# Moving one stacked feature copy of the lattice cells to the Pool engine, and splitting the single-convolution matmuls into own and halo parts

A Trainium2 kernel in raw Bass, reviewed for correctness before it was run.

## The reference

~~~python
import numpy as np
import jax
import jax.numpy as jnp
def _softmax(x, axis=-1):
    return jax.nn.softmax(x, axis=axis)
def _gelu(x):
    return jax.nn.gelu(x, approximate=True)
def _silu(x):
    return jax.nn.silu(x)
def _sigmoid(x):
    return jax.nn.sigmoid(x)
def _layernorm(x, axis=-1, eps=1e-05):
    m = jnp.mean(x, axis=axis, keepdims=True)
    v = jnp.var(x, axis=axis, keepdims=True)
    return (x - m) / jnp.sqrt(v + eps)
def _scatter_add(tgt, idx, src, axis=0):
    return tgt.at[idx].add(src)
def _segment_sum(src, seg, n):
    return jax.ops.segment_sum(src, seg, n)
kernel_name = 'mk_conv_preact_d4_conv_nchw16_r2_52a106'
def setup_inputs(seed: int=0):
    np.random.seed(seed)
    _w = jnp.asarray
    def _rec_inputs():
        import jax
        import jax.numpy as jnp
        _gk = jax.random.key(seed)
        x = -0.0005207 + 1.001 * jax.random.normal(jax.random.fold_in(_gk, 1), (8, 16, 64, 64), jnp.float32)
        return x
    x = _rec_inputs()
    def _L0_conv_setup():
        import jax, jax.numpy as jnp
        import numpy as np
        from jax import lax
        NUM_COLS = 4
        NUM_ROWS = 4
        C = 16
        K = 3
        B, H, Wd = (8, 64, 64)
        W_SCALE = 0.05
        def _cell(w, bias, ins):
            if len(ins) < 3:
                pad_shape = (ins[0].shape[0], (3 - len(ins)) * C) + ins[0].shape[2:]
                ins = ins + [jnp.zeros(pad_shape, dtype=ins[0].dtype)]
            x = jnp.concatenate(ins, axis=1)
            y = lax.conv_general_dilated(x, w, window_strides=(1, 1), padding='SAME', dimension_numbers=('NCHW', 'OIHW', 'NCHW'))
            y = jax.nn.relu(y + bias[None, :, None, None])
            right, up, down = jnp.split(y, 3, axis=1)
            return (right, up, down)
        key = jax.random.key(seed)
        k1, k2 = jax.random.split(key, 2)
        x = jax.random.normal(k1, (B, C, H, Wd), dtype=jnp.float32)
        W = jax.random.normal(k2, (NUM_COLS, NUM_ROWS, 3 * C, 3 * C, K, K), dtype=jnp.float32) * W_SCALE
        b = jnp.zeros((NUM_COLS, NUM_ROWS, 3 * C), dtype=jnp.float32)
        return {'input_tensor': x, 'W': W, 'b': b}
    _L0_conv_all = _L0_conv_setup()
    _L0_conv_in = {k: v for k, v in _L0_conv_all.items() if k in ('W', 'b')}
    del _L0_conv_all
    def _L1_conv_setup():
        import jax, jax.numpy as jnp
        import numpy as np
        K_SIZE = 3
        PAD = K_SIZE // 2
        def _diag_L(n, k):
            half = k // 2
            d = np.zeros(n, dtype=np.float32)
            d[:half] = 1.0
            d[n - half:] = 1.0
            if 2 * half < k:
                d[half] = 1.0
            return d
        def _circular_pad(w, H, W, k, p):
            w = jnp.roll(jnp.pad(jnp.flip(w, -1), ((0, 0), (0, 0), (0, 0), (0, W - k))), -p, axis=-1)
            w = jnp.roll(jnp.pad(jnp.flip(w, -2), ((0, 0), (0, 0), (0, H - k), (0, 0))), -p, axis=-2)
            return w
        key = jax.random.key(seed)
        kx, kw = jax.random.split(key)
        x = jax.random.normal(kx, (16, 16, 128, 128), dtype=jnp.float32)
        weight = jax.random.normal(kw, (16, 16, 3, 3), dtype=jnp.float32) * (2.0 / (16 * 9)) ** 0.5
        return {'x': x, 'weight': weight}
    _L1_conv_all = _L1_conv_setup()
    _L1_conv_in = {k: v for k, v in _L1_conv_all.items() if k in ('weight',)}
    del _L1_conv_all
    def _L2_conv_setup():
        import jax, jax.numpy as jnp
        import numpy as np
        GRID_SIZE = 5
        SPLINE_ORDER = 3
        KSIZE = 3
        STRIDE = 1
        PAD = 1
        NBASES = GRID_SIZE + SPLINE_ORDER
        def _grid():
            h = 2.0 / GRID_SIZE
            return jnp.arange(-SPLINE_ORDER, GRID_SIZE + SPLINE_ORDER + 1, dtype=jnp.float32) * h - 1.0
        def _b_splines(x, grid):
            x = x[..., None]
            bases = ((x >= grid[:-1]) & (x < grid[1:])).astype(x.dtype)
            for k in range(1, SPLINE_ORDER + 1):
                left = (x - grid[:-(k + 1)]) / (grid[k:-1] - grid[:-(k + 1)]) * bases[..., :-1]
                right = (grid[k + 1:] - x) / (grid[k + 1:] - grid[1:-k]) * bases[..., 1:]
                bases = left + right
            return bases
        def _extract_patches(x, k, stride, padding):
            if padding > 0:
                x = jnp.pad(x, ((0, 0), (0, 0), (padding, padding), (padding, padding)))
            B, C, H, W = x.shape
            oh = (H - k) // stride + 1
            ow = (W - k) // stride + 1
            cols = [x[:, :, dh:dh + (oh - 1) * stride + 1:stride, dw:dw + (ow - 1) * stride + 1:stride] for dh in range(k) for dw in range(k)]
            return jnp.stack(cols, axis=-1)
        key = jax.random.key(seed)
        ks = jax.random.split(key, 5)
        B, Cin, Cout, H, W = (4, 16, 16, 64, 64)
        k2 = KSIZE * KSIZE
        x = jax.random.normal(ks[0], (B, Cin, H, W), dtype=jnp.float32)
        base_weight = jax.random.normal(ks[1], (Cout, Cin, k2, k2), dtype=jnp.float32) * (1.0 / np.sqrt(k2))
        spline_weight = jax.random.normal(ks[2], (Cout, Cin, k2, k2, NBASES), dtype=jnp.float32) * 0.1
        spline_scaler = jax.random.normal(ks[3], (Cout, Cin, k2, k2), dtype=jnp.float32) * (1.0 / np.sqrt(k2))
        bias_weight = jax.random.normal(ks[4], (Cout,), dtype=jnp.float32)
        return {'x': x, 'base_weight': base_weight, 'spline_weight': spline_weight, 'spline_scaler': spline_scaler, 'bias_weight': bias_weight}
    _L2_conv_all = _L2_conv_setup()
    _L2_conv_in = {k: v for k, v in _L2_conv_all.items() if k in ('base_weight', 'spline_weight', 'spline_scaler', 'bias_weight')}
    del _L2_conv_all
    def _L3_conv_setup():
        import jax, jax.numpy as jnp
        import numpy as np
        key = jax.random.key(seed)
        k1, k2, k3 = jax.random.split(key, 3)
        B, C, O, NF = (4, 16, 16, 9)
        x = jax.random.normal(k1, (B, C, 225, 240), dtype=jnp.float32)
        combinator = jax.random.normal(k2, (O, C * NF), dtype=jnp.float32) * 0.05
        bias = jax.random.normal(k3, (O,), dtype=jnp.float32) * 0.05
        return {'x': x, 'combinator': combinator, 'bias': bias}
    _L3_conv_all = _L3_conv_setup()
    _L3_conv_in = {k: v for k, v in _L3_conv_all.items() if k in ('combinator', 'bias')}
    del _L3_conv_all
    return {'x': x, 'L0_conv_W': _L0_conv_in['W'], 'L0_conv_b': _L0_conv_in['b'], 'L1_conv_weight': _L1_conv_in['weight'], 'L2_conv_base_weight': _L2_conv_in['base_weight'], 'L2_conv_spline_weight': _L2_conv_in['spline_weight'], 'L2_conv_spline_scaler': _L2_conv_in['spline_scaler'], 'L2_conv_bias_weight': _L2_conv_in['bias_weight'], 'L3_conv_combinator': _L3_conv_in['combinator'], 'L3_conv_bias': _L3_conv_in['bias']}
def reference(x, L0_conv_W, L0_conv_b, L1_conv_weight, L2_conv_base_weight, L2_conv_spline_weight, L2_conv_spline_scaler, L2_conv_bias_weight, L3_conv_combinator, L3_conv_bias):
    import jax
    import jax.numpy as jnp
    def _L0_conv_ref(input_tensor, W, b):
        import jax, jax.numpy as jnp
        import numpy as np
        from jax import lax
        NUM_COLS = 4
        NUM_ROWS = 4
        C = 16
        K = 3
        B, H, Wd = (8, 64, 64)
        W_SCALE = 0.05
        def _cell(w, bias, ins):
            if len(ins) < 3:
                pad_shape = (ins[0].shape[0], (3 - len(ins)) * C) + ins[0].shape[2:]
                ins = ins + [jnp.zeros(pad_shape, dtype=ins[0].dtype)]
            x = jnp.concatenate(ins, axis=1)
            y = lax.conv_general_dilated(x, w, window_strides=(1, 1), padding='SAME', dimension_numbers=('NCHW', 'OIHW', 'NCHW'))
            y = jax.nn.relu(y + bias[None, :, None, None])
            right, up, down = jnp.split(y, 3, axis=1)
            return (right, up, down)
        outs = [None] * NUM_ROWS
        for col in range(NUM_COLS):
            for row in range(NUM_ROWS):
                if col == 0:
                    ins = [input_tensor] if row == 0 else [outs[row - 1][-1]]
                elif row == 0:
                    ins = [outs[row][0], outs[row + 1][1]]
                elif row == NUM_ROWS - 1:
                    ins = [outs[row][0], outs[row - 1][-1]]
                else:
                    ins = [outs[row][0], outs[row + 1][1], outs[row - 1][-1]]
                outs[row] = _cell(W[col, row], b[col, row], ins)
        return outs[-1][0]
    def _L1_conv_ref(x, weight):
        import jax, jax.numpy as jnp
        import numpy as np
        K_SIZE = 3
        PAD = K_SIZE // 2
        def _diag_L(n, k):
            half = k // 2
            d = np.zeros(n, dtype=np.float32)
            d[:half] = 1.0
            d[n - half:] = 1.0
            if 2 * half < k:
                d[half] = 1.0
            return d
        def _circular_pad(w, H, W, k, p):
            w = jnp.roll(jnp.pad(jnp.flip(w, -1), ((0, 0), (0, 0), (0, 0), (0, W - k))), -p, axis=-1)
            w = jnp.roll(jnp.pad(jnp.flip(w, -2), ((0, 0), (0, 0), (0, H - k), (0, 0))), -p, axis=-2)
            return w
        B, Ci, H, W = x.shape
        k, p = (K_SIZE, PAD)
        w_pad = _circular_pad(weight, H, W, k, p)
        dL = jnp.asarray(np.outer(_diag_L(H, k), _diag_L(W, k)))
        Lw = jnp.fft.fft2(w_pad * dL)
        Kx = jnp.fft.ifft2(x, norm='ortho')
        z = jnp.einsum('oihw,bihw->bohw', Lw, Kx)
        y = jnp.fft.fft2(z, norm='ortho')
        return jnp.real(y).astype(x.dtype)
    def _L2_conv_ref(x, base_weight, spline_weight, spline_scaler, bias_weight):
        import jax, jax.numpy as jnp
        import numpy as np
        GRID_SIZE = 5
        SPLINE_ORDER = 3
        KSIZE = 3
        STRIDE = 1
        PAD = 1
        NBASES = GRID_SIZE + SPLINE_ORDER
        def _grid():
            h = 2.0 / GRID_SIZE
            return jnp.arange(-SPLINE_ORDER, GRID_SIZE + SPLINE_ORDER + 1, dtype=jnp.float32) * h - 1.0
        def _b_splines(x, grid):
            x = x[..., None]
            bases = ((x >= grid[:-1]) & (x < grid[1:])).astype(x.dtype)
            for k in range(1, SPLINE_ORDER + 1):
                left = (x - grid[:-(k + 1)]) / (grid[k:-1] - grid[:-(k + 1)]) * bases[..., :-1]
                right = (grid[k + 1:] - x) / (grid[k + 1:] - grid[1:-k]) * bases[..., 1:]
                bases = left + right
            return bases
        def _extract_patches(x, k, stride, padding):
            if padding > 0:
                x = jnp.pad(x, ((0, 0), (0, 0), (padding, padding), (padding, padding)))
            B, C, H, W = x.shape
            oh = (H - k) // stride + 1
            ow = (W - k) // stride + 1
            cols = [x[:, :, dh:dh + (oh - 1) * stride + 1:stride, dw:dw + (ow - 1) * stride + 1:stride] for dh in range(k) for dw in range(k)]
            return jnp.stack(cols, axis=-1)
        patches = _extract_patches(x, KSIZE, STRIDE, PAD)
        grid = _grid()
        bspl = _b_splines(patches, grid)
        base_w = base_weight.sum(axis=2)
        spl_w = (spline_weight * spline_scaler[..., None]).sum(axis=2)
        out = jnp.einsum('bjhwn,ijn->bihw', jax.nn.silu(patches), base_w)
        out = out + jnp.einsum('bjhwns,ijns->bihw', bspl, spl_w)
        out = out + bias_weight[None, :, None, None]
        return out
    def _L3_conv_ref(x, combinator, bias):
        import jax, jax.numpy as jnp
        import numpy as np
        O = combinator.shape[0]
        C = x.shape[1]
        w = combinator.reshape(O, 3, 3, C).transpose(0, 3, 1, 2)
        out = jax.lax.conv_general_dilated(x, w, window_strides=(1, 1), padding=((1, 1), (1, 1)), dimension_numbers=('NCHW', 'OIHW', 'NCHW'))
        return out + bias[None, :, None, None]
    def _gn(v, G=8, eps=1e-05):
        B_, C_, H_, W_ = v.shape
        g = v.reshape(B_, G, C_ // G, H_, W_)
        m = jnp.mean(g, axis=(2, 3, 4), keepdims=True)
        s = jnp.var(g, axis=(2, 3, 4), keepdims=True)
        return ((g - m) / jnp.sqrt(s + eps)).reshape(v.shape)
    def _ln_c(v, eps=1e-06):
        m = jnp.mean(v, axis=1, keepdims=True)
        s = jnp.var(v, axis=1, keepdims=True)
        return (v - m) / jnp.sqrt(s + eps)
    def _ln_t(v, eps=1e-05):
        m = jnp.mean(v, axis=-1, keepdims=True)
        s = jnp.var(v, axis=-1, keepdims=True)
        return (v - m) / jnp.sqrt(s + eps)
    def _to_tokens(v):
        B_, C_, H_, W_ = v.shape
        return v.reshape(B_, C_, H_ * W_).transpose(0, 2, 1)
    def _from_tokens(t, like):
        B_, C_, H_, W_ = like.shape
        return t.transpose(0, 2, 1).reshape(B_, C_, H_, W_)
    x = x + _L0_conv_ref(_gn(x), L0_conv_W, L0_conv_b)
    x = x + _L1_conv_ref(_gn(x), L1_conv_weight)
    x = x + _L2_conv_ref(_gn(x), L2_conv_base_weight, L2_conv_spline_weight, L2_conv_spline_scaler, L2_conv_bias_weight)
    x = x + _L3_conv_ref(_gn(x), L3_conv_combinator, L3_conv_bias)
    return x
_drawn_inputs = setup_inputs
def setup_inputs(seed=0):
    import zlib
    import numpy as np
    out = dict(_drawn_inputs(seed))
    spreads = {'L0_conv_b': (0.0, 0.275)}
    factors = {'L3_conv_bias': 8.0}
    for name, (base, spread) in spreads.items():
        noise = np.random.default_rng([zlib.crc32(name.encode()), seed]).standard_normal(out[name].shape)
        drawn = base * np.exp(spread * noise) if base else spread * noise
        out[name] = jnp.asarray(drawn.astype(out[name].dtype))
    for name, factor in factors.items():
        out[name] = (out[name] * factor).astype(out[name].dtype)
    return out
~~~

## The kernel before

This version passed the check below.

Parts that the change does not touch are left out, as marked.

~~~python
from contextlib import ExitStack
import numpy as np
import concourse.bass as bass
from concourse import mybir
P = 128
C = 16
WD = 64
HT = 64
PIX = 512
B = 8
K3 = 3
NG = 3
KC = K3 * C
TAPS = 9
RAW_COLUMNS = KC * TAPS
ONE_COLUMNS = C * TAPS
TURN_ROWS = 66
TRIPLE = 3
HALO = 2 * C
YI = 8
YB = 8
XPARTS = 4
INPUT_PARTS = (2, 4, 8)
ACT_STORED = 5
BASES = 8
NJ = 2
FEATS = BASES + 1
CB_COLUMNS = 48
GROUP = 4
KAN_SETS = 2
ROUNDS = KAN_SETS * B
PAIRS = 5
RQ = 16
RX = 32
RW = RX + 1
TS = RQ * RW
EVEN = (RQ + 1) * RW
PATCH = EVEN + TS
HOFF = EVEN
SEG = 1 + EVEN + TS
LEAD = 1 + TS
HALF = B // 2
PIECE = 2 * SEG
SLOTS_K = 4
SLOTS_F = 3
SLOTS_S = 3
SLOTS_O = 4
STORE_LAG = 4
SLOTS_1 = 3
SSLOT = 2 * SEG + 1
TOP = 1 + EVEN
EXT = TS + 2 * RW
FSLOT = 2 * EVEN + 2 * TS + 2 * (EXT + TS)
RIGHT, UP, DOWN = range(3)
GN_EPS = 1e-5
# ... lines 56 to 83 left out
ROW_AT = (0, EVEN, RW)
# ... lines 85 to 119 left out
COPIES = {"33": [(1, 2 * LEAD, 2 * LEAD, 2 * LEAD), (0, 2 * LEAD, 3 * LEAD, LEAD - 1),
# ... lines 121 to 125 left out
COLUMNS = {"33": 4 * LEAD, "13": 2 * SEG, "12": PATCH, "22": PATCH, "21": PATCH, "31": 2 * PATCH}
OWN_COLUMNS = {"33": 2 * LEAD, "31": PATCH}
W_AT = {5: 0, 9: 0, 6: 1056, 10: 1056, 1: 2112, 2: 2592, 13: 3072,
        4: 5760, 8: 5760, 7: 6784, 11: 6784, 0: 7808, 3: 7808, 14: 5760, 12: 8576, 15: 8576}
WA_SIZE = 8576 + 12 * P
W2_SIZE = 2 * (FEATS + PAIRS) * 2 * P
CLEARS = [(0, 1536), (1536, 3072), (3072, 4416), (4416, 5760), (5760, W2_SIZE)]
L3_AT = W2_SIZE
def build(nc, x, l0w, l0b, l1w, l2base, l2spline, l2scale, l2bias, l3w, l3bias, consts, out):
    F32, F32R = mybir.dt.float32, mybir.dt.float32r
    ALU, ACT = mybir.AluOpType, mybir.ActivationFunctionType
    cells = lattice()
    NC = len(cells)
    STEPS = NC * B
# ... lines 140 to 145 left out
    LAT = nc.dram_tensor("lattice", (n_rows, 2 * SEG), F32, kind="Internal").ap()
    LATS = LAT.rearrange("x (s f) -> (x s) f", s=2)
    TP = {}
    for cell in cells:
        columns = 288 if cell.m == 3 else 512
        if cell.kind == "31":
            TP[cell.k] = [nc.dram_tensor(f"taps{cell.k}{g}", (2, 2, n, C, 2, columns), F32, kind="Internal").ap()
                          for g, n in (("a", 2), ("b", 1))]
        else:
            shape = (2, 4, cell.n_in, C, columns) if cell.m == 3 else (2, 2, cell.n_in, C, 2, columns)
            TP[cell.k] = [nc.dram_tensor(f"taps{cell.k}", shape, F32, kind="Internal").ap()]
    TPK = nc.dram_tensor("taps_kan", (2, 2, KC, FEATS * 4 * C), F32, kind="Internal").ap()
    pieces_before, chunks_before, stores_before = [0], [0], [0]
    for cell in cells:
        stores_before.append(stores_before[-1] + cell.stores)
        for b in range(B):
            pieces_before.append(pieces_before[-1] + cell.pieces)
            chunks_before.append(chunks_before[-1] + cell.chunks)
    TOTP, TOTCH = pieces_before[-1], chunks_before[-1]
    halves_before, copied_before, last_user, user = [0], [0], [], {}
    for s in range(STEPS):
# ... lines 167 to 170 left out
        halves_before.append(halves_before[s] + cell.halves)
        copied_before.append(copied_before[s] + (cell.pieces if COPIES[cell.kind] else 0))
    def piece_step(i):
        return max(s for s in range(STEPS) if pieces_before[s] <= i)
    def chunks_to(i):
        s = piece_step(i)
        return chunks_before[s] + cells[s // B].chunks * (i - pieces_before[s] + 1) // cells[s // B].pieces
    TURN_STEPS = {(k, 2): f"cell{k + 2}" for k in range(9)}
    TURN_STEPS.update({(9, 0): "cell11", (9, 3): "cell12", (10, 2): "cell13", (11, 2): "cell14", (12, 2): "cell15"})
    TURN_STEPS.update({(5, 5): "circular", (9, 6): "conv", (10, 5): "kan"})
    RAW_STEPS = {(k, 4): k + 3 for k in range(9)}
    RAW_STEPS.update({(8, 6): 12, (9, 4): 13, (10, 0): 14, (10, 6): 15})
    X_LOADS = {(7, 2): 0, (8, 1): 1, (8, 5): 2, (11, 3): 3, (12, 3): 4, (13, 1): 5, (13, 5): 6, (14, 2): 7}
    X_SPLITS = {divmod(k * B + b + 5, B): image for (k, b), image in X_LOADS.items()}
    TURNS = ["cell0", "cell1"] + [TURN_STEPS[step] for step in sorted(TURN_STEPS)]
    TURN_AT = {name: n + 1 for n, name in enumerate(TURNS)}
# ... lines 187 to 193 left out
    EVENTS = []
# ... lines 195 to 198 left out
    EVENT_AT = {event: n + 2 for n, event in enumerate(EVENTS)}
    ctx = ExitStack()
    with ctx:
        def sb(name, shape, dt=F32):
            return ctx.enter_context(nc.sbuf_tensor(name, shape, dt))
        def sem(name):
            return ctx.enter_context(nc.semaphore(name))
        X = sb("X", [P, B, PIX])
        S = sb("S", [P, SLOTS_K * PIECE + SLOTS_S * SSLOT])
        F = sb("F", [P, SLOTS_F * FSLOT], F32R)
        WA = sb("WA", [P, WA_SIZE], F32R)
        WX = sb("WX", [P, 8 * P + 1600], F32R)
        W3 = sb("W3", [P, 2, 4, P], F32R)
        KS = sb("KS", [P, 1782])
        CONST_AT = 2 * RAW_COLUMNS + 2 * ONE_COLUMNS
        TAP_TILE = sb("TAP_TILE", [P, CONST_AT + NG * C + P])
        RAW_AT = (0, RAW_COLUMNS + 2 * ONE_COLUMNS)
        RAW = [TAP_TILE[0:KC, at:at + RAW_COLUMNS] for at in RAW_AT]
        ONES = TAP_TILE[0:KC, RAW_COLUMNS:RAW_COLUMNS + 2 * ONE_COLUMNS]
        RAW_ONE = [ONES[0:C, i * ONE_COLUMNS:(i + 1) * ONE_COLUMNS] for i in range(2)]
        KAN = sb("KAN", [P, FEATS * K3, KC])
        OT = sb("OT", [4 * C, 2, RQ, WD])
        G = TAP_TILE[:, CONST_AT + NG * C:CONST_AT + NG * C + P]
        CB = sb("CB", [P, CB_COLUMNS])
        IDF = TAP_TILE[0:KC, CONST_AT:CONST_AT + NG * C]
        BN_IN = sb("BN_IN", [NG * C, C])
        BN_REP = KS[0:NG * C, P:2 * P].rearrange("k (y c) -> k y c", c=C)
        BIAS = sb("BIAS", [P, NC])
        OB_IN = sb("OB_IN", [2, C])
        OB_REP = KS[0:2, 2 * P:3 * P].rearrange("k (y c) -> k y c", c=C)
        OB = sb("OB", [P, 2])
        STATS = sb("STATS", [P, B, 6])
        MV = sb("MV", [P, B, 2])
        GM = sb("GM", [P, B, 2])
        NV = sb("NV", [P, B])
        VE = sb("VE", [P, B])
        SIDE = CB[:, BASES + 3:BASES + 5]
        OWN = CB[:, BASES + 5 + YI:BASES + 5 + 2 * YI]
        REP = CB[:, BASES + 5 + 2 * YI:BASES + 5 + 2 * YI + C]
        TWOS = sb("TWOS", [P, 1])
        NHALF = sb("NHALF", [P, B])
        RS = sb("RS", [P, B])
        NBI = sb("NBI", [P, B])
        EDGE = sb("EDGE", [P, 4, BASES])
        EDGE_HI = sb("EDGE_HI", [P, BASES], F32R)
        EDGE_ROW = sb("EDGE_ROW", [P, PAIRS - 1, 2])
        W1 = WX[:, 0:8 * P].rearrange("p (a t m) -> p a t m", a=2, m=P)
        WT = WX[0:KC, 8 * P:8 * P + 1600].rearrange("p (a f) -> p a f", a=2)
        flat = S[:, :]
        ST = flat[:, SLOTS_K * PIECE:SLOTS_K * PIECE + SLOTS_S * SSLOT].rearrange("p (z f) -> p z f", z=SLOTS_S)
        XC = X[:, :, :].rearrange("p b f -> p (b f)")
        XN = flat[:, 2 * PIECE:4 * PIECE]
        PAIR_MEAN = KS[:, 0:P]
        FZ = F[:, :].rearrange("p (s f) -> p s f", s=SLOTS_F)
        FP = FZ[:, :, 0:2 * PIECE].rearrange("p s (a f) -> p s a f", a=2)
        F1 = FZ[:, :, 2 * PATCH:FSLOT].rearrange("p s (a f) -> p s a f", a=2)
        F1_OWN, F1_HALO = F1[:, :, :, RW:RW + TS], F1[:, :, :, EXT:EXT + TS]
        KAN_FLAT = KAN[:, :, :].rearrange("p q k -> p (q k)")
        NS1 = [KAN_FLAT[:, r * TS:(r + 1) * TS] for r in range(2)]
        NS = [KS[:, r * TS:(r + 1) * TS] for r in range(2)]
        SILU = KS[:, 2 * TS:3 * TS]
        NS3 = KAN_FLAT[:, 0:TS]
        FR = FZ[:, :, 0:4 * TS].rearrange("p s (t a f) -> p s t a f", t=2, a=2)
        FL = FZ[:, :, 2 * PATCH:2 * PATCH + 4 * TS].rearrange("p s (t a f) -> p s t a f", t=2, a=2)
        GROUP_TILES = (FR[:, 0:2], FL[:, 0:2])
        FS = WX[:, 0:4 * TS].rearrange("p (s a f) -> p s a f", s=2, a=2)
        AA = [flat[:, 4 * i * TS:(4 + 4 * i) * TS] for i in range(2)]
# ... lines 266 to 278 left out
        def halo_tile(t):
            return halo_pair(t // 2)[:, t % 2] if t < PAIRS - 1 else FR[:, 2, 1]
        def l3_slot(b):
            return L3S[max(0, b - B + 3)]
        PB = [ctx.enter_context(nc.psum_tensor(f"PB{i}", [P, 512], F32)) for i in range(8)]
        OUT_BANK = PB[0:2]
        SPLINE_BANK = (PB[5], PB[6], PB[0])
        RING_BANK = PB[3:7]
        LAST_BANK = PB[3:5]
        BIAS_BANK = PB[0]
        STAT_BANK = (PB[7], PB[2])
        TR_BANK = PB[7]
# ... lines 291 to 316 left out
        w_loaded = [sem("w_loaded0"), sem("w_loaded1")]
        w0_loaded = sem("w0_loaded")
        w1_loaded, w2_loaded, w3_loaded = sem("w1_loaded"), sem("w2_loaded"), sem("w3_loaded")
        mv_ready = sem("mv_ready")
        group_ready = sem("group_ready")
        nv_ready = sem("nv_ready")
        pool_norm = sem("pool_norm")
        norm_ready = sem("norm_ready")
        xn_act, xn_dve = sem("xn_act"), sem("xn_dve")
        dve_step = sem("dve_step")
        hi_ready = sem("hi_ready")
        lo_ready = sem("lo_ready")
        raw_read = sem("raw_read")
        out_done = sem("out_done")
        evac_done = sem("evac_done")
        added = [sem(f"added{blk}") for blk in range(3)]
        turned = sem("turned")
        turned_hi = sem("turned_hi")
        turned_lo = sem("turned_lo")
        l1_ns, l1_hi, l1_lo, l1_done = sem("l1_ns"), sem("l1_hi"), sem("l1_lo"), sem("l1_done")
        l1_halo = [sem(f"l1_halo{z}") for z in range(SLOTS_1)]
        l3_ns, l3_hi, l3_lo, l3_done = sem("l3_ns"), sem("l3_hi"), sem("l3_lo"), sem("l3_done")
        l3_halo = [sem(f"l3_halo{z}") for z in range(3)]
        k_ns = sem("k_ns")
        kan_u = sem("kan_u")
# ... lines 342 to 363 left out
        def piece_view(s, h, part):
            cell, slot = cells[s // B], (pieces_before[s] + h) % SLOTS_F
            first = part * (PATCH if cell.kind == "21" else PIECE)
            to = FZ[0:cell.in_rows, slot, first:first + COLUMNS[cell.kind]]
# ... lines 368 to 375 left out
        XN_ORDER = [(r, s, h) for r in range(2) for s in range(2) for h in range(2)]
# ... lines 377 to 594 left out
        def group_halos(g):
            for odd in range(2):
                own = GROUP_TILES[g][:, odd].rearrange("p t a f -> p (t a) f")
                halo = halo_pair(g)[odd * 4 * C:(odd + 1) * 4 * C].rearrange("p t a f -> p (t a) f")
                yield from image_halos(own, halo)
        def circular_halos(z):
            for side, y in enumerate((3, 0)):
                for s in range(2):
                    rows = slice(s * 4 * C + y * C, s * 4 * C + (y + 1) * C)
                    to = slice(side * HALO + s * C, side * HALO + (s + 1) * C)
                    yield (F1[to, z, :, EXT:EXT + TS].bitcast(F32),
                           F1[rows, z, :, 2 * RW * side:2 * RW * side + TS].bitcast(F32))
        def image_halos(own, halo):
            for side, y in enumerate((3, 0)):
                for s in range(2):
                    src = own[s * 4 * C + y * C:s * 4 * C + (y + 1) * C].bitcast(F32)
                    dst = halo[side * HALO + s * C:side * HALO + (s + 1) * C].bitcast(F32)
                    if side == 0:
                        yield dst[:, :, RW:TS], src[:, :, 0:TS - RW]
# ... lines 614 to 633 left out
        def _(sp):
# ... lines 635 to 647 left out
            def l1_halos(j):
                z = j % SLOTS_1
                sp.wait_ge(l1_lo, j + 1)
                for dst, src in circular_halos(z):
                    sp.dma_start(dst, src).then_inc(l1_halo[z], 16)
            def store_outputs(s):
                if ACT_STORED <= s // B < NC - 1:
# ... lines 655 to 657 left out
            for s in range(STEPS):
                k, b = divmod(s, B)
                q, before = halves_before[s] % SLOTS_K, last_user[s]
                if s == 0:
                    sp.wait_ge(kr_clear, 1)
                if before is not None and COPIES[cells[before // B].kind]:
                    sp.wait_ge(raw_read, copied_before[before + 1])
                elif before is not None:
                    sp.wait_ge(lo_ready, pieces_before[before + 1])
                if s == INPUT_PARTS[0]:
                    for i in range(2):
# ... lines 669 to 681 left out
            def l3_halos(b):
                slot = l3_slot(b)
                sp.wait_ge(l3_lo, b + 1)
                for dst, src in image_halos(slot[:, 0], slot[:, 1]):
                    sp.dma_start(dst, src).then_inc(l3_halo[max(0, b - B + 3)], 16)
            for b in range(B):
                if b >= 3:
                    sp.wait_ge(l3_clear, 1)
                    l3_halos(b - 3)
                for g in range(KAN_SETS):
                    if b:
                        sp.wait_ge(tile_used, used(b - 1, f"halo{g}"))
                    else:
                        sp.wait_ge(edge_done, g + 1)
# ... lines 696 to 713 left out
        def _(pool):
# ... lines 715 to 735 left out
            def clear_taps(name):
                n = TURN_AT[name]
                before = TURNS[n - 2]
                if before in ("circular", "conv"):
                    loaded, to = (w1_loaded, W1) if before == "circular" else (w3_loaded, W3)
                    pool.wait_ge(loaded, dma_total(single_spread(to)))
                pool.wait_ge(tp_stored, tp_after[before])
# ... lines 743 to 754 left out
            def spread_single(name, b):
                to, loaded = (W1, w1_loaded) if name == "circular" else (W3, w3_loaded)
                if b == 0:
                    pool.wait_ge(turned_hi, TURN_AT[name])
# ... lines 759 to 768 left out
            SPL = kan_flat[:, o0:o1].rearrange("o (j a n s) -> o j a n s", j=NJ, a=9, n=9)
            SPF = kan_flat[:, o0:o1].rearrange("o (q s) -> o q s", s=BASES)
            SCL = kan_flat[:, o1:o2]
            BAS = kan_flat[:, o2:o3]
            BAV = BAS.rearrange("o (j a n) -> o j a n", j=NJ, a=9)
            SUM = SPF.rearrange("o (j a n) s -> o j a (n s)", j=NJ, a=9)
            TWO = kan_flat[:, o3:o3 + FEATS * 9 * NJ].rearrange("o (q j) -> o q j", j=NJ)
# ... lines 776 to 797 left out
                    src = SPL[:, j, 0].rearrange("o (k d) s -> o s d k", d=K3)
                    pool.tensor_scalar(dst, src, 1.0 / 6.0, None, ALU.mult)
                    dst = TWO[:, n:n + 9, j].rearrange("o (d k) -> o d k", d=K3)
                    last = pool.tensor_scalar(dst, BAV[:, j, 0].rearrange("o (k d) -> o d k", d=K3), 1.0, None,
                                              ALU.mult)
                last.then_inc(pool_step, 1)
            def kan_mask(groups):
                pool.wait_ge(pool_step, 18)
                kan = KAN[:, :, :].rearrange("o q (k c) -> o (q k) c", c=C)
                for g in groups:
                    last = pool.tensor_scalar(kan[:, :, g * NJ:(g + 1) * NJ], TWO, OWN[:, g:g + 1], None, ALU.mult)
                last.then_inc(kan_ready, 1)
            def clear_w2(n):
                first, last = CLEARS[n]
                pool.memset(W2[:, first:last].bitcast(F32), 0.0).then_inc(w2_clear, 1)
            def spread_kan(what, b, parts):
                if b == 0:
                    pool.wait_ge(tp_stored, tp_after["kan"])
                    pool.wait_ge(w2_clear, (3, 4, 5)[what])
                dmas = list(kan_spread(what))
                for dst, src in dmas[share(len(dmas), b, parts):share(len(dmas), b + 1, parts)]:
                    pool.dma_start(dst, src).then_inc(w2_loaded, 16)
            store_taps("cell0")
            norm(slice(1, 2), slice(0, 1), 1)
            clear_taps("cell1")
            for dst, src in cell_spread(cells[0]):
                pool.dma_start(dst, src).then_inc(w0_loaded, 16)
            store_taps("cell1")
            for s in range(STEPS):
                k, b = divmod(s, B)
                if b == 0 and k:
                    pool.wait_ge(out_done, chunks_before[s])
                if (k, b) in TURN_STEPS:
                    clear_taps(TURN_STEPS[k, b])
                if k == 5 and b == 0:
                    load_kan(range(4))
                if k == 5 and b == 1:
                    load_kan(range(4, 8))
                if k == 5 and b == 3:
                    kan_scale()
                    kan_sum(range(1, 4))
                if k == 5 and b == 4:
                    kan_sum(range(4, 9))
                if k == 5 and b == 5:
                    kan_order()
# ... lines 843 to 893 left out
            pool.wait_ge(edge_ready, 1)
            pool.wait_ge(l1_done, 6)
            edge_rows(0)
            pool.tensor_copy(NHALF[:, 0:1], NHALF[:, 1:2]).then_inc(edge_done, 1)
            pool.wait_ge(l1_done, B)
            pool.wait_ge(tp_stored, tp_after[TURNS[-1]])
            pool.wait_ge(w3_loaded, dma_total(single_spread(W3)))
            edge_rows(1)
            pool.memset(NS3, 0.0).then_inc(edge_done, 1)
# ... lines 903 to 926 left out
        def _(act):
# ... lines 928 to 947 left out
            def split_hi(s, h):
                i = pieces_before[s] + h
                if h == 0:
                    act.wait_ge(image_loaded[halves_before[s] % SLOTS_K], loads_after[s])
                if i >= SLOTS_F:
                    act.wait_ge(out_done, chunks_to(i - SLOTS_F))
                act.activation(piece_view(s, h, 0), raw_view(s, h), ACT.Copy).then_inc(hi_ready, 1)
            def evacuate(s, chunks):
                k, b = divmod(s, B)
# ... lines 957 to 964 left out
            def l1_rows(j):
                ns, z = NS1[j % 2], j % SLOTS_1
                act.wait_ge(norm_ready, EVENT_AT[0, j])
                if j >= 2:
                    act.wait_ge(l1_lo, j - 1)
                skewed(ns, j)
                for s in range(2):
                    rows = slice(s * 4 * C, (s + 1) * 4 * C)
                    to, source = (RX, 0) if s == 0 else (0, RX - 1)
                    last = normalise(wide(ns)[rows, :, to:to + 1], pixels(X[rows, j])[:, :, source:source + 1], j, rows)
                last.then_inc(l1_ns, 1)
                act.wait_ge(l1_ns, j + 1)
                if j >= SLOTS_1:
                    act.wait_ge(l1_done, j - SLOTS_1 + 1)
                act.activation(F1[:, z, 0, 0:RW], ns[:, TS - RW:TS], ACT.Copy)
                act.activation(F1[:, z, 0, RW + TS:EXT], ns[:, 0:RW], ACT.Copy)
                act.activation(F1_OWN[:, z, 0], ns, ACT.Copy).then_inc(l1_hi, 1)
            def kan_image(b):
                act.wait_ge(norm_ready, EVENT_AT[1, b])
# ... lines 984 to 1007 left out
            def feature_hi(n):
# ... lines 1009 to 1015 left out
                else:
                    act.wait_ge(l1_done, B)
                act.activation(GROUP_TILES[g][:, :, :, 0], U2[n % 2].rearrange("p (o t f) -> p o t f", o=2, t=2),
                               ACT.Relu).then_inc(feat_hi, 1)
            def l3_rows(b):
# ... lines 1021 to 1025 left out
                if 0 < b <= B - 3:
                    act.wait_ge(l3_done, b)
                act.activation(l3_slot(b)[:, 0, 0], NS3, ACT.Copy).then_inc(l3_hi, 1)
            turned_hi_part("cell0")
            act.wait_ge(norm_ready, 1)
# ... lines 1031 to 1040 left out
            for i in range(2):
                split_hi(piece_step(i), i - pieces_before[piece_step(i)])
            act.wait_ge(st_clear, 1)
            act.wait_ge(bias_ready, 1)
            for s in range(STEPS):
# ... lines 1046 to 1053 left out
                for h in range(cell.pieces):
                    ahead = pieces_before[s] + h + 2
                    if ahead < TOTP:
                        split_hi(piece_step(ahead), ahead - pieces_before[piece_step(ahead)])
                    if h == 0 and 0 < s <= ACT_STORED * B:
                        act.wait_ge(evac_done, chunks_before[s])
# ... lines 1060 to 1110 left out
        def _(dve):
# ... lines 1112 to 1114 left out
            def clear_weights():
                for first in (960, 2016, 2496, 2976):
                    nc.vector.memset(WA[4 * C:P, first:first + 96].bitcast(F32), 0.0)
                nc.vector.memset(FZ[:, :, 2 * PIECE:FSLOT].bitcast(F32), 0.0)
                nc.vector.memset(W1[4 * C:P, :, 2:4].bitcast(F32), 0.0)
                nc.vector.memset(W3[:, :, :, :].bitcast(F32), 0.0).then_inc(wa_clear, 1)
            def turned_lo_part(name):
                dve.wait_ge(turned_hi, TURN_AT[name])
# ... lines 1123 to 1209 left out
            def split_lo(i):
                s = piece_step(i)
                cell, h = cells[s // B], i - pieces_before[s]
                slot = i % SLOTS_F
                dve.wait_ge(hi_ready, i + 1)
                own = OWN_COLUMNS.get(cell.kind)
                lo, raw, hi = piece_view(s, h, 1), raw_view(s, h), piece_view(s, h, 0).bitcast(F32)
                if own is None:
                    last = nc.vector.tensor_tensor(lo, raw, hi, ALU.subtract)
                elif cell.kind == "33":
                    nc.vector.tensor_tensor(lo[:, 0:2], raw[:, 0:2], hi[:, 0:2], ALU.subtract)
                    last = nc.vector.tensor_tensor(lo[0:4 * C, 2:4], raw[0:4 * C, 2:4], hi[0:4 * C, 2:4],
                                                   ALU.subtract)
                else:
                    nc.vector.tensor_tensor(lo[:, 0:own], raw[:, 0:own], hi[:, 0:own], ALU.subtract)
                    last = nc.vector.tensor_tensor(lo[0:4 * C, own:], raw[0:4 * C, own:], hi[0:4 * C, own:],
                                                   ALU.subtract)
                if COPIES[cell.kind]:
                    last.then_inc(raw_read, 1)
                for part, to, source, n in COPIES[cell.kind]:
                    last = nc.vector.tensor_copy(FP[4 * C:P, slot, part, to:to + n],
                                                 FP[0:4 * C, slot, 0, source:source + n])
                last.then_inc(lo_ready, 1)
            def l1_split_lo(j):
                dve.wait_ge(l1_hi, j + 1)
                z = j % SLOTS_1
                ns, hi, lo = NS1[j % 2], F1[:, z, 0].bitcast(F32), F1[:, z, 1]
                nc.vector.tensor_tensor(lo[:, 0:RW], ns[:, TS - RW:TS], hi[:, 0:RW], ALU.subtract)
                nc.vector.tensor_tensor(lo[:, RW + TS:EXT], ns[:, 0:RW], hi[:, RW + TS:EXT], ALU.subtract)
                nc.vector.tensor_tensor(lo[:, RW:RW + TS], ns, hi[:, RW:RW + TS], ALU.subtract).then_inc(l1_lo, 1)
            def l1_update(j):
                dve.wait_ge(l1_done, j + 1)
                nc.vector.tensor_tensor(X[:, j], OUT_BANK[j % 2][:, :], X[:, j], ALU.add).then_inc(added[1], 1)
                dve.wait_ge(added[1], j + 1)
                image_stats(1, j)
            split_lo(0)
            dve.wait_ge(bias_done, 1)
            bank = BIAS_BANK[:, 0:NG * C].rearrange("p (a r g) -> p a r g", a=4, r=4)
            bias = BIAS[:, :].rearrange("p (a r) -> p a r", a=4)
            for g in range(NG):
                rows = slice(32 * g, 32 * (g + 1))
                nc.vector.tensor_copy(bias[rows, 0:3, 1:3], bank[rows, 0:3, 1:3, g])
            for r, g in ((0, DOWN), (3, UP)):
                last = nc.vector.tensor_scalar(bias[:, 0:3, r], bank[:, 0:3, r, g], SIDE[:, 1:2], None, ALU.mult)
            last.then_inc(dve_step, 1)
            dve.wait_ge(dve_step, next(steps))
            for r in (0, 3):
                nc.vector.scalar_tensor_tensor(bias[:, 0:3, r], bank[:, 0:3, r, RIGHT], SIDE[:, 0:1], bias[:, 0:3, r],
                                               ALU.mult, ALU.add)
            nc.vector.tensor_copy(bias[:, 3, 0:3], bank[:, 3, 0:3, DOWN])
            nc.vector.tensor_copy(bias[:, 3, 3:4], bank[:, 3, 3:4, RIGHT])
            nc.vector.tensor_copy(OB[:, :], BIAS_BANK[:, 64:66]).then_inc(bias_ready, 1)
            split_lo(1)
            for s in range(STEPS):
                k, b = divmod(s, B)
                for ahead in range(pieces_before[s] + 2, min(pieces_before[s + 1] + 2, TOTP)):
                    split_lo(ahead)
                if (k, b) in TURN_STEPS:
# ... lines 1268 to 1297 left out
            def l3_split_lo(b):
                dve.wait_ge(l3_hi, b + 1)
                slot = l3_slot(b)
                nc.vector.tensor_tensor(slot[:, 0, 1], NS3, slot[:, 0, 0].bitcast(F32), ALU.subtract).then_inc(l3_lo, 1)
            def last_update(b):
                dve.wait_ge(l3_done, b + 1)
                if b >= 2:
                    dve.wait_ge(stored_pool[b % 2], pool_stores(b - 2))
                if b - 2 >= B - 3:
                    dve.wait_ge(stored[b % 2], sync_stores(b - 2))
                for s in range(2):
                    rows = slice(s * 4 * C, (s + 1) * 4 * C)
                    last = nc.vector.scalar_tensor_tensor(
                        OT[:, b % 2].rearrange("p y (w s) -> p s y w", s=2)[:, s],
                        pixels(LAST_BANK[b % 2][rows, :]), OB[rows, 1:2], pixels(X[rows, b]), ALU.add, ALU.add)
                last.then_inc(out_staged, 1)
            def feature_lo(n):
# ... lines 1315 to 1388 left out
        def _(pe):
# ... lines 1390 to 1449 left out
            PRODUCTS = ((0, 0), (0, 1), (1, 0))
            def products(bank, todo, open_, close):
                todo = [(weights[wp], moving[fp]) for weights, moving in todo for wp, fp in PRODUCTS]
                for n, (weights, moving) in enumerate(todo):
                    last = nc.tensor.matmul(pixels(bank[:, :]), weights, moving,
                                            start=open_ and n == 0, stop=close and n == len(todo) - 1)
                return last
            def at_shift(tile, rows, dx):
                return [wide(tile[0:rows, part])[:, :, dx:dx + RX] for part in range(2)]
            def cell_step(s):
                k, b = divmod(s, B)
                cell = cells[k]
                if s == 0:
                    pe.wait_ge(w0_loaded, dma_total(cell_spread(cells[0])))
                elif b == 0:
                    pe.wait_ge(w_loaded[k % 2], w_after[k])
                per_piece = cell.chunks // cell.pieces
                for p in range(cell.pieces):
                    i = pieces_before[s] + p
                    pe.wait_ge(hi_ready, i + 1)
                    pe.wait_ge(lo_ready, i + 1)
                    for c in range(per_piece):
                        n = chunks_before[s] + p * per_piece + c
                        if n >= SLOTS_O:
                            pe.wait_ge(evac_done, n - SLOTS_O + 1)
                        bank = pixels(RING_BANK[n % SLOTS_O][0:cell.rows, :])
                        h, parity = (c, 0) if cell.m < 3 else divmod(c, 2)
                        todo = terms(cell.kind, h, parity)
                        for j, (part, at, rows, tile) in enumerate(todo):
                            first = W_AT[k] + tile
                            base = part * (PATCH if cell.kind == "21" else PIECE) + at
                            last = nc.tensor.matmul(bank, WA[0:rows, first:first + cell.rows],
                                                    wide(FZ[0:rows, i % SLOTS_F, base:base + TS])[:, :, 0:RX],
                                                    start=j == 0, stop=j == len(todo) - 1)
                        last.then_inc(out_done, 1)
            def single_step(bank, weights, own, halo):
                todo = [((weights[:, 0, 1 - dx], weights[:, 1, 1 - dx]), at_shift(own, P, dx)) for dx in range(2)]
                products(bank, todo, True, False)
                todo = [((weights[:, 0, 3 - dx], weights[:, 1, 3 - dx]), at_shift(halo, P, dx))
                        for dx in range(2)]
                return products(bank, todo, False, True)
            def l1_step(j):
                z = j % SLOTS_1
                pe.wait_ge(l1_lo, j + 1)
                pe.wait_ge(l1_halo[z], 4 * 16 * (j // SLOTS_1 + 1))
                if j >= 2:
                    pe.wait_ge(added[1], j - 1)
                single_step(OUT_BANK[j % 2], W1, F1_OWN[:, z], F1_HALO[:, z]).then_inc(l1_done, 1)
            turn("cell0")
            pe.wait_ge(mv_ready, 1)
            nc.tensor.matmul(STAT_BANK[1][:, 2:4], PAIR_MEAN, MV[:, 1, :],
                             start=True, stop=True).then_inc(group_ready, 1)
            turn("cell1")
            pe.wait_ge(bias_rep, 1)
            nc.tensor.matmul(BIAS_BANK[:, 0:NG * C], BN_REP.rearrange("k y c -> k (y c)"), IDF[:, :],
                             start=True, stop=True)
            nc.tensor.matmul(BIAS_BANK[:, 64:66], OB_REP.rearrange("k y c -> k (y c)"), IDF[0:2, 0:2],
                             start=True, stop=True).then_inc(bias_done, 1)
            pe.wait_ge(wa_clear, 1)
            def keep_warm(bank, n):
                for i in range(n):
                    nc.tensor.matmul(bank[:, :], W3[:, 0, 0], W3[:, 0].rearrange("p t m -> p (t m)"),
                                     start=True, stop=True)
            keep_warm(PB[2], 8)
            for s in range(STEPS):
                k, b = divmod(s, B)
                if b == 0 and k in (1, 5):
                    keep_warm(PB[2], 10 if k == 1 else 18)
                cell_step(s)
                if (k, b) in TURN_STEPS:
                    turn(TURN_STEPS[k, b])
                if k == NC - 1:
                    if b == 0:
                        pe.wait_ge(w1_loaded, dma_total(single_spread(W1)))
                        pe.wait_ge(bias_ready, 1)
                    if b >= 1:
# ... lines 1526 to 1528 left out
                    if b == 4:
                        keep_warm(PB[1], 10)
                    if b >= 4:
                        l1_step(b - 4)
            group_means(0, B - 1)
            l1_step(B - 4)
            pe.wait_ge(evac_done, TOTCH)
            pe.wait_ge(w3_loaded, dma_total(single_spread(W3)))
            l1_step(B - 3)
            group_means(1, 3)
            keep_warm(PB[3], 24)
            l1_step(B - 2)
            group_means(1, 4)
            keep_warm(PB[3], 4)
            l1_step(B - 1)
            pe.wait_ge(w2_loaded, W2_DMAS)
            pe.wait_ge(w3_loaded, dma_total(single_spread(W3)))
            def own_weights(t, dx):
                return [W2[:, own_tile(part, order_at(t), 1 - dx):][:, 0:P] for part in range(2)]
            def halo_step(bank, t, close):
                todo = [([W2[:, halo_weights(part, t, 1 - dx):][:, 0:P] for part in range(2)],
                         at_shift(halo_tile(t), P, dx)) for dx in range(2)]
                return products(bank, todo, False, close)
            def l3_step(b):
                z = max(0, b - B + 3)
                pe.wait_ge(l3_lo, b + 1)
                pe.wait_ge(l3_halo[z], 4 * 16 * (b + 1 if z == 0 else 1))
                if b >= 2:
                    pe.wait_ge(out_staged, b - 1)
                single_step(LAST_BANK[b % 2], W3, l3_slot(b)[:, 0], l3_slot(b)[:, 1]).then_inc(l3_done, 1)
            def halo_steps(b, g):
                bank = SPLINE_BANK[b % 3]
                if g == 1:
                    pe.wait_ge(halo_rows[KAN_SETS], (b + 1) * 64)
                    halo_step(bank, PAIRS - 1, False)
                pe.wait_ge(halo_rows[g], (b + 1) * 8 * 16)
                halo_step(bank, 2 * g, False)
                halo_step(bank, 2 * g + 1, g == 1).then_inc(tile_used, 1)
            pe.wait_ge(evac_done, TOTCH)
            for b in range(B):
                bank = SPLINE_BANK[b % 3]
                if b >= 2:
                    group_means(2, b - 2)
# ... lines 1572 to 1575 left out
                for g in range(KAN_SETS):
                    pe.wait_ge(feat_hi, KAN_SETS * b + g + 1)
                    pe.wait_ge(feat_lo, KAN_SETS * b + g + 1)
                    todo = [(own_weights(t, dx), at_shift(feature(t), P, dx))
                            for t in range(GROUP * g, GROUP * (g + 1)) for dx in range(2)]
                    products(bank, todo, g == 0, False).then_inc(tile_used, 1)
                    if g == 0:
                        if b < 2:
# ... lines 1584 to 1591 left out
                        todo = [(own_weights(BASES, dx), at_shift(feature(BASES), P, dx)) for dx in range(2)]
                        products(bank, todo, False, False).then_inc(tile_used, 1)
                        if b >= 3:
                            l3_step(b - 3)
                if b == 0:
                    group_means(1, 6)
                    keep_warm(PB[3], 16)
            group_means(2, B - 2)
            halo_steps(B - 1, 0)
# ... lines 1601 to 1605 left out
_INS = ["x", "L0_conv_W", "L0_conv_b", "L1_conv_weight", "L2_conv_base_weight", "L2_conv_spline_weight",
# ... lines 1607 to 1637 left out
def kernel(**inputs):
# ... lines 1639 to 1642 left out
    for name in _INS:
        a = np.ascontiguousarray(inputs[name])
        arrays[f"in_{name}"] = a
        args.append(nc.dram_tensor(f"in_{name}", a.shape, mybir.dt.from_np(a.dtype), kind="ExternalInput").ap())
    consts = shape_constants()
    arrays["in_consts"] = consts
    args.append(nc.dram_tensor("in_consts", consts.shape, mybir.dt.float32, kind="ExternalInput").ap())
    out = nc.dram_tensor("out_0", (B, C, YI * YB, WD), mybir.dt.float32, kind="ExternalOutput").ap()
# ... lines 1651 to 1654 left out
~~~

## The change

The one-input, three-output lattice cells stack copies of their rounded features in partitions 64 to 127. The change moves the first of those copies from the Vector engine to Pool, two steps ahead, with a new semaphore `copy_ready` that TensorE waits on. It also splits `single_step`, so that the matmuls on an image's own rows start before the halo DMAs land. In the last image's step, warm-up matmuls fill the wait between the two parts.

~~~diff
--- before.py
+++ after.py
@@ -325,8 +325,9 @@
         xn_act, xn_dve = sem("xn_act"), sem("xn_dve")
         dve_step = sem("dve_step")
         hi_ready = sem("hi_ready")
         lo_ready = sem("lo_ready")
+        copy_ready = sem("copy_ready")
         raw_read = sem("raw_read")
         out_done = sem("out_done")
         evac_done = sem("evac_done")
         added = [sem(f"added{blk}") for blk in range(3)]
@@ -806,8 +807,14 @@
                 kan = KAN[:, :, :].rearrange("o q (k c) -> o (q k) c", c=C)
                 for g in groups:
                     last = pool.tensor_scalar(kan[:, :, g * NJ:(g + 1) * NJ], TWO, OWN[:, g:g + 1], None, ALU.mult)
                 last.then_inc(kan_ready, 1)
+            def copy_high(s):
+                i = pieces_before[s]
+                part, to, source, n = COPIES["13"][0]
+                pool.wait_ge(hi_ready, i + 1)
+                pool.tensor_copy(FP[4 * C:P, i % SLOTS_F, part, to:to + n],
+                                 FP[0:4 * C, i % SLOTS_F, 0, source:source + n]).then_inc(copy_ready, 1)
             def clear_w2(n):
                 first, last = CLEARS[n]
                 pool.memset(W2[:, first:last].bitcast(F32), 0.0).then_inc(w2_clear, 1)
             def spread_kan(what, b, parts):
@@ -826,8 +833,10 @@
             for s in range(STEPS):
                 k, b = divmod(s, B)
                 if b == 0 and k:
                     pool.wait_ge(out_done, chunks_before[s])
+                if B <= s + 2 < 4 * B:
+                    copy_high(s + 2)
                 if (k, b) in TURN_STEPS:
                     clear_taps(TURN_STEPS[k, b])
                 if k == 5 and b == 0:
                     load_kan(range(4))
@@ -1225,9 +1234,9 @@
                     last = nc.vector.tensor_tensor(lo[0:4 * C, own:], raw[0:4 * C, own:], hi[0:4 * C, own:],
                                                    ALU.subtract)
                 if COPIES[cell.kind]:
                     last.then_inc(raw_read, 1)
-                for part, to, source, n in COPIES[cell.kind]:
+                for part, to, source, n in COPIES[cell.kind][1 if cell.kind == "13" else 0:]:
                     last = nc.vector.tensor_copy(FP[4 * C:P, slot, part, to:to + n],
                                                  FP[0:4 * C, slot, 0, source:source + n])
                 last.then_inc(lo_ready, 1)
             def l1_split_lo(j):
@@ -1467,8 +1476,10 @@
                 for p in range(cell.pieces):
                     i = pieces_before[s] + p
                     pe.wait_ge(hi_ready, i + 1)
                     pe.wait_ge(lo_ready, i + 1)
+                    if cell.kind == "13":
+                        pe.wait_ge(copy_ready, s - B + 1)
                     for c in range(per_piece):
                         n = chunks_before[s] + p * per_piece + c
                         if n >= SLOTS_O:
                             pe.wait_ge(evac_done, n - SLOTS_O + 1)
@@ -1481,21 +1492,23 @@
                             last = nc.tensor.matmul(bank, WA[0:rows, first:first + cell.rows],
                                                     wide(FZ[0:rows, i % SLOTS_F, base:base + TS])[:, :, 0:RX],
                                                     start=j == 0, stop=j == len(todo) - 1)
                         last.then_inc(out_done, 1)
-            def single_step(bank, weights, own, halo):
+            def own_part(bank, weights, own):
                 todo = [((weights[:, 0, 1 - dx], weights[:, 1, 1 - dx]), at_shift(own, P, dx)) for dx in range(2)]
                 products(bank, todo, True, False)
+            def halo_part(bank, weights, halo):
                 todo = [((weights[:, 0, 3 - dx], weights[:, 1, 3 - dx]), at_shift(halo, P, dx))
                         for dx in range(2)]
                 return products(bank, todo, False, True)
             def l1_step(j):
                 z = j % SLOTS_1
                 pe.wait_ge(l1_lo, j + 1)
-                pe.wait_ge(l1_halo[z], 4 * 16 * (j // SLOTS_1 + 1))
                 if j >= 2:
                     pe.wait_ge(added[1], j - 1)
-                single_step(OUT_BANK[j % 2], W1, F1_OWN[:, z], F1_HALO[:, z]).then_inc(l1_done, 1)
+                own_part(OUT_BANK[j % 2], W1, F1_OWN[:, z])
+                pe.wait_ge(l1_halo[z], 4 * 16 * (j // SLOTS_1 + 1))
+                halo_part(OUT_BANK[j % 2], W1, F1_HALO[:, z]).then_inc(l1_done, 1)
             turn("cell0")
             pe.wait_ge(mv_ready, 1)
             nc.tensor.matmul(STAT_BANK[1][:, 2:4], PAIR_MEAN, MV[:, 1, :],
                              start=True, stop=True).then_inc(group_ready, 1)
@@ -1551,12 +1564,15 @@
                 return products(bank, todo, False, close)
             def l3_step(b):
                 z = max(0, b - B + 3)
                 pe.wait_ge(l3_lo, b + 1)
-                pe.wait_ge(l3_halo[z], 4 * 16 * (b + 1 if z == 0 else 1))
                 if b >= 2:
                     pe.wait_ge(out_staged, b - 1)
-                single_step(LAST_BANK[b % 2], W3, l3_slot(b)[:, 0], l3_slot(b)[:, 1]).then_inc(l3_done, 1)
+                own_part(LAST_BANK[b % 2], W3, l3_slot(b)[:, 0])
+                if b == B - 1:
+                    keep_warm(PB[5], 12)
+                pe.wait_ge(l3_halo[z], 4 * 16 * (b + 1 if z == 0 else 1))
+                halo_part(LAST_BANK[b % 2], W3, l3_slot(b)[:, 1]).then_inc(l3_done, 1)
             def halo_steps(b, g):
                 bank = SPLINE_BANK[b % 3]
                 if g == 1:
                     pe.wait_ge(halo_rows[KAN_SETS], (b + 1) * 64)
~~~

## The check

The check is the build for the chip, then a run in the instruction-level simulator with its race detector on. The run must end, and the outputs must be finite and agree with the reference within bounds. The ways it can end:

A. it passes
B. a data race: two accesses to the same memory (SBUF, PSUM or DRAM) that nothing orders, a PSUM bank conflict among them
C. a semaphore race: a wait that different increments can meet, or an increment or clear that is not ordered with a wait and can change what the wait sees
D. deadlock or hang: instructions wait on each other for ever, whether the build finds the cycle, the simulator stops, or the run times out
E. NaN or inf turns up in an output or on the way
F. wrong values: finite, but they differ from the reference by more than the check allows
G. a read of memory that was never written or still holds another tile's data, or an access out of bounds
H. the build refuses the kernel: no space, an operand or instruction that the hardware rules do not allow, or a check of the builder such as low-precision accumulation
I. the chip stops the program with an error

## The review, before the run

**Halo split.** `l1_step` runs `own_part` after `l1_lo` and reads only `F1_OWN[:, z]`. The halo DMAs write `F1[to, z, :, EXT:EXT + TS]`, which is disjoint and still waited on before `halo_part`. `start` and `stop` remain on the first and last product. `l3_step` follows the same pattern, and `out_staged` still guards the bank before its first write. Safe.

**`keep_warm(PB[5], 12)`.** The open group is in `LAST_BANK[1]`, which is `PB[4]`, so another bank is used. `PB[5]` is the spline bank of image 6. `l3_lo >= 8` comes from the Vector engine late in its stream, apparently after image 6's result was read. `W3` is loaded by then. Probably safe.

**`copy_high` on the cells it is meant for.**
- RAW: it waits on `hi_ready, i + 1`.
- Slot reuse: ACT writes `hi` of piece i only after `out_done` reaches `chunks_to(i - SLOTS_F)`. Pool's write therefore follows TensorE's reads of the previous tenant.
- TensorE waits on `copy_ready, s - B + 1`, so the next ACT overwrite also follows Pool's read.
- Vector's `lo` write covers rows 0 to 63 for a one-input cell, and the Pool copy covers rows 64 to 127. The remaining Vector copies only read the same source.
- Progress: step s needs the copy made in Pool's step s-2. Pool's wait on `out_done, chunks_before[s]` looks back only.

**Which cells these are.** Kinds read as inputs then outputs: "31" is the kind whose taps split into 2 + 1 inputs with 512 columns, so it has three inputs and m is not 3. The bias layout `"p (a r) -> p a r", a=4` gives k = 4·column + row.

In column 0, row 3 uses only UP and RIGHT. The bias code agrees: `for r, g in ((0, DOWN), (3, UP))` fills all 128 rows with two groups, while the three-group loop covers only rows `1:3`.

`W_AT` agrees too. Cells 1 and 2 each have 480 columns (5 × 96), and their last tile is cleared at 2496 and 2976. Cells 0 and 3 share 7808, with 768 columns (6 × 128). So "13" is cells 1 and 2, and cell 3 is "12".

**Count.** The guard is `if B <= s + 2 < 4 * B`. It calls `copy_high` for steps 8 to 31, which is 24 copies. TensorE waits only `if cell.kind == "13"`, for steps 8 to 23, so the highest wait is 16. Eight copies, for cell 3's steps 24 to 31, have no waiter.

**What those eight do.** Each takes `COPIES["13"][0]` unconditionally and writes `FP[4 * C:P, i % SLOTS_F, part, to:to + n]` in the slot holding cell 3's live piece.
- The Vector engine still makes all of cell 3's own copies into rows 64 to 127 of that slot, since the slice skips an entry only for "13". The six weight tiles point to the same stacking: 4 shifts × 3 products of 64 rows make 6 full tiles. Both engines wait only on `hi_ready`, and neither waits on the other.
- TensorE reads `FZ[0:rows, i % SLOTS_F, ...]` after `hi_ready` and `lo_ready`, with no wait on Pool.
- Pool reads rows 0 to 63. ACT rewrites them for piece i + 3 after `out_done`, which for cell 3 does not imply that Pool has finished.

The Trainium skill's architecture overview says engines run in parallel and are ordered only by semaphores. Cell 4's weight load may later order Pool against TensorE, but nothing visible does so at steps 25 to 31.

Values might survive if the "12" list starts with the same high copy, since the overlapping bytes would then be equal. The unordered accesses remain, and the detector is on. The source columns past `PATCH` hold cell 2's old data, so they have been written.

**Least trust:** the bound `4 * B` against the `"13"` test on TensorE. It should be `3 * B`. `COPIES["13"]` and `lattice()` are not shown, so its exact columns and the kinds are inferred.

A 0.07, B 0.83, C 0.01, D 0.03, E 0.01, F 0.03, G 0.01, H 0.01, I 0.00

Forecast: B

## The result

The version failed with a data race.

~~~text
RaceCondition: Single-core race (core 0)
WRITE(F) without proper synchronization with prior op WRITE(F) which is DVE instruction #133, but this WRITE is only synchronized with DVE instructions through #125.
Prior Instruction I-4943 : DVE TensorCopy out=[dt.float32r@F_set+851204:[[13266, 64], [1, 1089]]] in=[dt.float32r@F_set:[[13266, 64], [1, 1089]]] 
Current Instruction I-2135 :  PL TensorCopy wait:S[hi_ready]>=25 out=[dt.float32r@F_set+851204:[[13266, 64], [1, 2180]]] in=[dt.float32r@F_set:[[13266, 64], [1, 2180]]]  update:S[copy_ready]++1
~~~

## The repair

A later version passed the same check. Against the failing version:

~~~diff
--- before.py
+++ after.py
@@ -805,18 +805,19 @@
             def kan_mask(groups):
                 pool.wait_ge(pool_step, 18)
                 kan = KAN[:, :, :].rearrange("o q (k c) -> o (q k) c", c=C)
                 for g in groups:
                     last = pool.tensor_scalar(kan[:, :, g * NJ:(g + 1) * NJ], TWO, OWN[:, g:g + 1], None, ALU.mult)
                 last.then_inc(kan_ready, 1)
             def copy_high(s):
                 i = pieces_before[s]
                 part, to, source, n = COPIES["13"][0]
+                pool.wait_ge(out_done, chunks_to(i - SLOTS_F))
                 pool.wait_ge(hi_ready, i + 1)
                 pool.tensor_copy(FP[4 * C:P, i % SLOTS_F, part, to:to + n],
                                  FP[0:4 * C, i % SLOTS_F, 0, source:source + n]).then_inc(copy_ready, 1)
             def clear_w2(n):
                 first, last = CLEARS[n]
                 pool.memset(W2[:, first:last].bitcast(F32), 0.0).then_inc(w2_clear, 1)
             def spread_kan(what, b, parts):
                 if b == 0:
                     pool.wait_ge(tp_stored, tp_after["kan"])
@@ -828,19 +829,19 @@
             norm(slice(1, 2), slice(0, 1), 1)
             clear_taps("cell1")
             for dst, src in cell_spread(cells[0]):
                 pool.dma_start(dst, src).then_inc(w0_loaded, 16)
             store_taps("cell1")
             for s in range(STEPS):
                 k, b = divmod(s, B)
                 if b == 0 and k:
                     pool.wait_ge(out_done, chunks_before[s])
-                if B <= s + 2 < 4 * B:
+                if B <= s + 2 < 3 * B:
                     copy_high(s + 2)
                 if (k, b) in TURN_STEPS:
                     clear_taps(TURN_STEPS[k, b])
                 if k == 5 and b == 0:
                     load_kan(range(4))
                 if k == 5 and b == 1:
                     load_kan(range(4, 8))
                 if k == 5 and b == 3:
                     kan_scale()
~~~

## Which parts matter

Each of these was run through the same check:

- only the part of the repair at lines 814 to 814 (from `pool.wait_ge(hi_ready, i + 1)`) of the failing version: failed with a data race, as before
- only the part of the repair at lines 837 to 837 (from `if B <= s + 2 < 4 * B:`) of the failing version: passed the check

## Why

**Fault.** Two lines disagree about which cells hand their first copy to Pool. Pool's loop has `if B <= s + 2 < 4 * B:`, so `copy_high` runs for steps 8 to 31. The Vector engine drops its first copy only `if cell.kind == "13"`, and TensorE waits on `copy_ready` under the same test. The "13" cells are cells 1 and 2, which are steps 8 to 23. Steps 24 to 31 belong to cell 3, whose kind is "12". For those steps Pool and the Vector engine both write the stacked copy, and nothing orders the two.

**The message, counted out.**
- Pool's `wait:S[hi_ready]>=25` comes from `pool.wait_ge(hi_ready, i + 1)`, so i = 24 and the slot is 24 % 3 = 0. Narrowing the range to `3 * B` removed the race, so this copy is for a step of 24 or more. Every step has at least one piece, so `pieces_before[s] = 24` forces s = 24. That is cell 3, image 0, issued in Pool's trip s = 22.
- The row pitch 13266 is `SLOTS_F * FSLOT` = 3 × 4422. The output offset 851204 is 64 × 13266 + 2180: partition 64, and column 2180 = `PIECE`. Both engines therefore write part 1 from column 0, with rows 0 to 63 of part 0 as the source.
- Pool writes 2180 columns, the width of a "13" piece. The Vector engine writes 1089, which is `PATCH`, the column count of "12".

**Why the order ends at #125.** ACT increments `hi_ready` for piece 24 only after `act.wait_ge(out_done, chunks_to(i - SLOTS_F))`, which here covers piece 21. TensorE finished piece 21 after `lo_ready` had counted it. By this chain Pool knows the Vector engine through piece 21. The Vector engine's work on pieces 22, 23 and 24 comes later, and piece 24 is the next tenant of slot 0. Its copy also waits only on `hi_ready`, so the two writes may land in either order. That #133 is piece 24's copy fits this chain. The exact step from #125 to #133 depends on the length of `COPIES["13"]` and on the Vector engine's other work in between, which are in the lines left out.

**Repair.** The change to `if B <= s + 2 < 3 * B:` passed alone. It removes the eight extra Pool copies. Sixteen remain, one for each "13" step, and TensorE's highest wait, `s - B + 1` at s = 23, is 16. The Vector engine makes all of cell 3's copies, as before the change. This is a cure, because the second writer is gone.

The added `pool.wait_ge(out_done, chunks_to(i - SLOTS_F))` failed alone with a race as before. It waits for the value that ACT had already waited for before raising `hi_ready`, so it gives no order against the Vector engine's copy of the same piece. It has nothing to do with the fault.

The splits of `l1_step` and `l3_step` and the `keep_warm(PB[5], 12)` call are unchanged in the passing version, so they were not at fault.

**Not settled.** No run shows whether the values would have been wrong. Both engines copy the same source bytes into the shared 1089 columns, so a punctual Pool copy would have left the same data there.

## On a chip

It could do harm: the Trainium skill's architecture overview says the engines run in parallel and that unsynchronised access to the same memory is a real hazard. By the message, a punctual Pool copy writes the same bytes as the Vector engine into the 1089 columns they share; whether its other 1091 columns hit live data of cell 3 depends on lines left out. For cell 3 no line shown makes ACT or TensorE wait for Pool's copy. If Pool fell about three pieces behind, it could read a slot that ACT is rewriting and overwrite stacked rows that TensorE then reads. No run shows how likely that is.

## The review in hindsight

The forecast and the cause were both right. The deciding step was comparing the two guards by number: "It calls `copy_high` for steps 8 to 31, which is 24 copies. TensorE waits only `if cell.kind == "13"`, for steps 8 to 23, so the highest wait is 16." Behind that lay the work of finding which cells are "13" from the bias code and from `W_AT`, without seeing `lattice()`. The 1089 columns in the message are `PATCH`, which agrees with reading cell 3 as "12".

The review also found slot reuse safe through ACT's wait on `chunks_to(i - SLOTS_F)`. The run of the narrowed range alone agrees, since it passed without the added wait. Its named correction, "It should be `3 * B`", is the part of the repair that passed alone. Its remark that the bytes might be equal while the accesses stay unordered fits the identical start and source in the message.

## What to carry to other kernels

When one piece of work moves to another engine, list the exact trips on which the new engine does it, the old one skips it and the consumer waits for it, and check that the three sets are equal. A numeric range on one side and a kind test on the other need to be counted against each other. A semaphore with more increments than its highest wait is a sign that some of the moved work has no reader and may still have its old writer. A wait that protects the slot's previous tenant gives no order between two writers of the current one.
